# A change to a kernel

A Trainium2 kernel in raw Bass. Each change is traced through the code before it is run; then its result is given, and at the end why.

## The inputs

From the reference program:

~~~python
kernel_name = 'mk_prb_d1_jaxref_r8_938b06'
~~~

The reference program's inputs, by name, type and shape:

~~~text
L0_attn_x: float32 [16, 256, 128]
L0_attn_ln1_w: float32 [128]
L0_attn_ln1_b: float32 [128]
L0_attn_Wqk: float32 [32, 128]
L0_attn_bqk: float32 [32]
L0_attn_Wv: float32 [256, 128]
L0_attn_bv: float32 [256]
L0_attn_Wg: float32 [256, 128]
L0_attn_bg: float32 [256]
L0_attn_Wo: float32 [128, 256]
L0_attn_bo: float32 [128]
L0_attn_ln2_w: float32 [128]
L0_attn_ln2_b: float32 [128]
L0_attn_gamma: float32 [4, 32]
L0_attn_beta: float32 [4, 32]
L0_attn_pos_emb: float32 [65]
L0_ffn_W_r: float32 [128, 128]
L0_ffn_W_k: float32 [128, 128]
L0_ffn_W_v: float32 [128, 128]
L0_ffn_mu_r: float32 [128]
L0_ffn_mu_k: float32 [128]
~~~

## The kernel

This version passes the check below. Parts that the changes do not touch are left out, as marked.

~~~python
from contextlib import ExitStack
import concourse.bass as bass
from concourse import mybir
ALU = mybir.AluOpType
# ... lines 5 to 11 stand in the diff
QK = 32
E = 256
EC = E // P
GROUP = 64
HG = P // GROUP
UNIT = 512
# ... lines 18 to 30 stand in the diff
    assert x.shape[1] == SEQ and tokens % UNIT == 0 and units % 2 == 0 and units >= 4
    x_units = x.rearrange("(u b) (t p) d -> u p (b t) d", b=NB, p=P)
    out_units = out.rearrange("(u b) (t p) d -> u p (b t) d", b=NB, p=P)
    scratch = nc.dram_tensor("bias_rows", (GROUP, P), F32, kind="Internal").ap()
    with ExitStack() as ctx:
        def sb(name, shape, dt=F32):
            return ctx.enter_context(nc.sbuf_tensor(name, shape, dt))
        def sem(name):
            return ctx.enter_context(nc.semaphore(name))
        w = sb("w", [P, W_ALL])
# ... lines 41 to 55 stand in the diff
        posb = sb("posb", [2 * MAX_REL + 1, GROUP])
        biasrow = sb("biasrow", [GROUP, P])
        bias = sb("bias", [P, GROUP])
        heads = sb("heads", [P, 4 * QK])
# ... lines 60 to 66 stand in the diff
        pbias = sb("pbias", [P, EC + 1])
        X = [sb(f"X{p}", [P, NT, D]) for p in range(2)]
        st = sb("st", [P, NT, 6])
        mv = sb("mv", [P, NT, 2])
        var = sb("var", [P, 2, NT])
        rstd = sb("rstd", [P, 2, NT])
        shift1 = sb("shift1", [P, NT])
        xn = sb("xn", [P, NT, D])
        xa = sb("xa", [P, NT, D])
        xnT = sb("xnT", [P, NB, SEQ + 1])
# ... lines 77 to 82 left out
        kact = sb("kact", [P, UNIT])
        rt = sb("rt", [P, UNIT])
# ... lines 85 to 88 left out
        Z = sb("Z", [P, NB, SEQ])
# ... lines 90 to 105 left out
        ps = ctx.enter_context(nc.psum_tensor("ps", [P, 8, 512], F32))
        ident = cst[:, C_ID:C_ID + P]
        rope = cst[:, C_ROPE:C_ROPE + SEQ]
        p_lk = p_kv = p_qk = ps[:, 0, :]
        p_heads = p_k = ps[:, 1, :]
        p_r = p_o = ps[:, 2, :]
        p_att = p_v = ps[:, 3:5, :]
        p_scores = p_ffn = ps[:, 5, :]
        p_xn, p_xa = ps[:, 6, :], ps[:, 7, :]
        p_posrow = ps[0:GROUP, 3, 0:P]
        p_g = ps[:, 6:8, :]
        w_loaded, vec_loaded, cst_loaded = sem("w_loaded"), sem("vec_loaded"), sem("cst_loaded")
        brow_loaded, ln2_loaded, pos_loaded = sem("brow_loaded"), sem("ln2_loaded"), sem("pos_loaded")
# ... lines 119 to 127 stand in the diff
        xaT_done = sem("xaT_done")
        xhi_ready, xlo_ready, xnT_ready = sem("xhi_ready"), sem("xlo_ready"), sem("xnT_ready")
        step_ready, mix_ready = sem("step_ready"), sem("mix_ready")
        qk_done, s_ready, Z_ready = sem("qk_done"), sem("s_ready"), sem("Z_ready")
        heads_done, lk_done = sem("heads_done"), sem("lk_done")
        heads_ready, lk_ready = sem("heads_ready"), sem("lk_ready")
        g_done, g_ready, v_done, v_ready = sem("g_done"), sem("g_ready"), sem("v_done"), sem("v_ready")
        scores_done, a1_ready, a2_ready = sem("scores_done"), sem("a1_ready"), sem("a2_ready")
        k_done, kr_ready, kact_ready = sem("k_done"), sem("kr_ready"), sem("kact_ready")
        r_done, rt_ready = sem("r_done"), sem("rt_ready")
        ffnv_done, ffn_ready, xb_ready, rest_ready = (
            sem("ffnv_done"), sem("ffn_ready"), sem("xb_ready"), sem("rest_ready"))
        kv_done, kvh_ready, kv_ready = sem("kv_done"), sem("kvh_ready"), sem("kv_ready")
        lq_ready = sem("lq_ready")
        att_done, gated_ready, o_done = sem("att_done"), sem("gated_ready"), sem("o_done")
        stats3_ready, aggr3_ready, var3_ready, rstd3_ready, o1_ready, y_ready = (
            sem("stats3_ready"), sem("aggr3_ready"), sem("var3_ready"), sem("rstd3_ready"),
            sem("o1_ready"), sem("y_ready"))
        block = ctx.enter_context(nc.Block())
        def later(u):
            return not isinstance(u, int) or u > 0
        def pipeline(eng, first, slot, last=None):
            first()
            slot(0, 0, True)
            with eng.Fori(0, units // 2 - 1) as j:
                slot(j, 1, True)
                slot(j + 1, 0, True)
            slot(units // 2 - 1, 1, False)
            if last:
                last()
        def following(i, p):
            return (i, 1) if p == 0 else (i + 1, 0)
# ... lines 160 to 166 stand in the diff
            sp.wait_ge(biasrow_stored, 16)
            skewed = bass.AP(scratch.tensor, GROUP - 1, [[P - 1, GROUP], [1, GROUP]])
            for h in range(HG):
                sp.dma_start(bias[h * GROUP:(h + 1) * GROUP, :], skewed).then_inc(bias_loaded, 16)
            def slot(i, p, load):
                u = i * 2 + p
                if load:
                    sp.wait_ge(xa_ready, u + 1)
                    sp.wait_ge(xn_ready, u + 1)
                    sp.wait_ge(xb_ready, u + 1)
                    sp.dma_start(X[p][:], x_units[u + 2]).then_inc(x_loaded[p], 16)
                sp.wait_ge(y_ready, NT * (u + 1))
                sp.dma_start(out_units[u], Y[:]).then_inc(y_stored, 16)
            slot(0, 0, True)
            with sp.Fori(0, units // 2 - 2) as j:
                slot(j, 1, True)
                slot(j + 1, 0, True)
            slot(units // 2 - 2, 1, True)
            slot(units // 2 - 1, 0, False)
            slot(units // 2 - 1, 1, False)
            sp.wait_ge(y_stored, 16 * units)
# ... lines 188 to 194 stand in the diff
            pool.wait_ge(setup_pool, 3 + NB)
            def rstds(n):
                pool.wait_ge(var_ready, 2 * (n + 1))
                if later(n):
                    pool.wait_ge(xa_ready, n)
# ... lines 200 to 215 stand in the diff
                if later(u):
# ... lines 217 to 228 stand in the diff
                pool.wait_ge(Z_ready, u + 1)
                pool.wait_ge(heads_ready, 4 * (u + 1))
                pool.tensor_tensor(lqs[QK:2 * QK, :], hd[0:QK, :], lqs[0:QK, :].bitcast(F32),
                                   ALU.subtract).then_inc(lq_ready, 1)
                pool.wait_ge(lq_ready, u + 1)
                pool.wait_ge(ln2_loaded, 32)
                pool.wait_ge(x_loaded[p], 16 * (i + 1))
                if later(u):
                    pool.wait_ge(rest_ready, u)
                pool.tensor_tensor(xb[:], X[p][:], ln2b[:].unsqueeze(1).to_broadcast([P, NT, D]),
                                   ALU.add).then_inc(xb_ready, 1)
                if later(u):
                    rstd3s(u - 1)
                pool.wait_ge(kr_ready, u + 1)
                if later(u):
                    pool.wait_ge(ffnv_done, u)
                pool.tensor_tensor(kact[:], kr[:], kr[:], ALU.mult).then_inc(kact_ready, 1)
                pool.wait_ge(ffn_ready, u + 1)
                pool.wait_ge(xb_ready, u + 1)
                if later(u):
                    pool.wait_ge(y_ready, NT * u)
                pool.tensor_tensor(rest[:], ffn[:], xb[:].rearrange("p t d -> p (t d)"),
                                   ALU.add).then_inc(rest_ready, 1)
            def rstd3s(n):
                pool.wait_ge(var3_ready, n + 1)
                if later(n):
                    pool.wait_ge(y_ready, NT * n)
                pool.tensor_tensor(rstd3[:], var3[:], mhalf[:, 0, :], ALU.pow).then_inc(rstd3_ready, 1)
            def last():
                rstd3s(units - 1)
# ... lines 259 to 308 stand in the diff
                for t in range(NT):
                    dve.bn_stats(st[:, t, :], X[p][:, t, :]).then_inc(stats_ready, 1)
            def variances(n):
# ... lines 312 to 314 left out
                dve.tensor_scalar(var[:, 0, :], mv[:, :, 1], EPS, None, ALU.add
                                  ).then_inc(var_ready, 1)
                dve.tensor_scalar(var[:, 1, :], mv[:, :, 1], 1.0 + EPS, EPS * EPS, ALU.mult, ALU.add
                                  ).then_inc(var_ready, 1)
            def shift(n):
                dve.wait_ge(rstd_ready, n + 1)
                if later(n):
                    dve.wait_ge(xn_ready, n)
                dve.scalar_tensor_tensor(out=shift1[:], in0=mv[:, :, 0], scalar=-1.0,
# ... lines 324 to 331 stand in the diff
                                             rstd[:, 1, t:t + 1], ALU.subtract, ALU.mult)
                last.then_inc(xa_ready, 1)
            def low_part(n):
                dve.wait_ge(xhi_ready, n + 1)
                if later(n):
                    dve.wait_ge(v_done, 2 * n)
                dve.tensor_tensor(xlo[:], p_xa, xhi[:].bitcast(F32), ALU.subtract
                                  ).then_inc(xlo_ready, 1)
            def mix(dst, mu):
                dve.scalar_tensor_tensor(out=dst[:], in0=step[:], scalar=vec[:, mu:mu + 1],
                                         in1=xnT[:, :, 0:SEQ], op0=ALU.mult, op1=ALU.add
                                         ).then_inc(mix_ready, 1)
            def linear_keys(n):
                dve.wait_ge(lk_done, n + 1)
                if later(n):
                    dve.wait_ge(kv_done, n)
                dve.tensor_copy(lk[:].rearrange("p t d -> p (t d)"), p_lk[:, 0:NT * QK]
                                ).then_inc(lk_ready, 1)
            def low_kv(n):
                for b in range(NB):
                    if later(n):
                        dve.wait_ge(att_done, EC * n)
                    dve.wait_ge(kvh_ready, NB * n + b + 1)
                    dve.scalar_tensor_tensor(out=kvs[2 * QK:3 * QK, b, :],
                                             in0=p_kv[2 * b * QK:(2 * b + 1) * QK, 0:E],
                                             scalar=1.0 / SEQ, in1=kvs[0:QK, b, :].bitcast(F32),
                                             op0=ALU.mult, op1=ALU.subtract).then_inc(kv_ready, 1)
            def gate(p, n):
                for c in range(EC):
                    dve.wait_ge(g_ready, EC * n + c + 1)
                    if later(n):
                        dve.wait_ge(o_done, n)
                    dve.wait_ge(att_done, EC * n + c + 1)
                    dve.tensor_tensor(gated[:, c, :], p_att[:, c, :], g[p][:, c, :], ALU.mult
                                      ).then_inc(gated_ready, 1)
            def out_norm(n):
                dve.wait_ge(o_done, n + 1)
                for t in range(NT):
                    dve.bn_stats(st2[:, t, :], p_o[:, t * D:(t + 1) * D]).then_inc(stats3_ready, 1)
            def out_variances(n):
# ... lines 372 to 374 left out
                dve.tensor_scalar(var3[:], mv2[:, :, 1], EPS, None, ALU.add).then_inc(var3_ready, 1)
                for t in range(NT):
                    dve.scalar_tensor_tensor(out=o1[:, t, :], in0=p_o[:, t * D:(t + 1) * D],
                                             scalar=mv2[:, t, 0:1], in1=ln2w[:],
                                             op0=ALU.subtract, op1=ALU.mult).then_inc(o1_ready, 1)
            def output(n):
                dve.wait_ge(o1_ready, NT * (n + 1))
                dve.wait_ge(rest_ready, n + 1)
                if later(n):
                    dve.wait_ge(y_stored, 16 * n)
                dve.wait_ge(rstd3_ready, n + 1)
                for t in range(NT):
                    dve.scalar_tensor_tensor(out=Y[:, t, :], in0=o1[:, t, :],
                                             scalar=rstd3[:, t:t + 1], in1=rest[:, t * D:(t + 1) * D],
                                             op0=ALU.mult, op1=ALU.add).then_inc(y_ready, 1)
            def first():
# ... lines 391 to 404 stand in the diff
                    gate(1 - p, u - 1)
                if more:
                    ni, np_ = following(i, p)
                    stats(ni, np_, u + 1)
                if more:
                    dve.wait_ge(stats_ready, NT * (u + 2))
                if later(u):
                    dve.wait_ge(r_done, u)
# ... lines 413 to 427 left out
                dve.scalar_tensor_tensor(out=a1[:], scalar=1.0 / GROUP,
# ... lines 429 to 431 left out
                                         op0=ALU.mult, op1=ALU.add).then_inc(a1_ready, 1)
                linear_keys(u)
                if later(u):
                    dve.wait_ge(att_done, EC * u)
                dve.wait_ge(a1_ready, u + 1)
                for h in range(HG):
                    at = slice(h * GROUP, (h + 1) * GROUP)
                    dve.scalar_tensor_tensor(out=a2[at, :, at], in0=a1[at, :, :], scalar=0.0,
                                             in1=a1[at, :, :], op0=ALU.max, op1=ALU.mult
                                             ).then_inc(a2_ready, 1)
                if more:
                    norm_twice(np_, u + 1)
                if later(u):
                    output(u - 1)
# ... lines 446 to 451 stand in the diff
                dve.wait_ge(ffnv_done, u + 1)
                dve.scalar_tensor_tensor(out=ffn[:], in0=rt[:], scalar=1.0, in1=p_ffn,
# ... lines 454 to 460 stand in the diff
                output(n)
            pipeline(dve, first, slot, last)
        @block.scalar
        def _(act):
            act.dma_start(cst[:], consts).then_inc(cst_loaded, 16)
            act.dma_start(vec[:], vectors).then_inc(vec_loaded, 16)
            act.dma_start(pos[:], pos_emb.unsqueeze(1)).then_inc(pos_loaded, 16)
            act.dma_start(brow[:, 0:E], bv.unsqueeze(0).to_broadcast([P, E])).then_inc(brow_loaded, 16)
            act.dma_start(brow[:, E:E + D], bo.unsqueeze(0).to_broadcast([P, D])).then_inc(brow_loaded, 16)
            act.dma_start(ln2w[:], ln2_w.unsqueeze(0).to_broadcast([P, D])).then_inc(ln2_loaded, 16)
# ... lines 471 to 476 stand in the diff
                    act.wait_ge(xT_done, n)
                for t in range(NT):
                    last = act.activation(xn[:, t, :], X[p][:, t, :], ACT.Identity,
                                          bias=shift1[:, t:t + 1], scale=rstd[:, 0, t:t + 1])
                last.then_inc(xn_ready, 1)
            def high_part(n):
                if later(n):
# ... lines 484 to 494 stand in the diff
                if later(n):
                    act.wait_ge(Z_ready, n)
                act.activation(s[:], p_qk[0:2 * QK, :], ACT.Silu, bias=pbias[0:2 * QK, EC:EC + 1]
                               ).then_inc(s_ready, 1)
            def silu_gate(p, n):
                for c in range(EC):
                    act.wait_ge(g_done, EC * n + c + 1)
                    if c == 0 and later(n) and later(n - 1):
                        act.wait_ge(gated_ready, EC * (n - 1))
                    act.activation(g[p][:, c, :], p_g[:, c, :], ACT.Silu, bias=pbias[:, c:c + 1]
                                   ).then_inc(g_ready, 1)
            def move_heads(n):
                act.wait_ge(heads_done, n + 1)
                if later(n):
                    act.wait_ge(att_done, EC * n)
                act.activation(hd[:], p_heads, ACT.Identity).then_inc(heads_ready, 1)
                act.activation(k[QK:2 * QK, :], p_heads[2 * QK:3 * QK, :], ACT.Identity).then_inc(heads_ready, 1)
                for r in (0, 2):
                    act.activation(lqs[r * QK:(r + 1) * QK, :], p_heads[0:QK, :], ACT.Identity
                                   ).then_inc(heads_ready, 1)
            def silu_values(n):
                for h in range(2):
                    act.wait_ge(v_done, 2 * n + h + 1)
                    if later(n):
                        act.wait_ge(att_done, 2 * n)
# ... lines 520 to 530 stand in the diff
            def slot(i, p, more):
                u = i * 2 + p
                if more:
                    ni, np_ = following(i, p)
                    act.wait_ge(x_loaded[np_], 16 * (ni + 1))
                    norm(np_, u + 1)
                act.wait_ge(k_done, u + 1)
                if later(u):
                    act.wait_ge(kact_ready, u)
                act.activation(kr[:], p_k, ACT.Relu).then_inc(kr_ready, 1)
                act.wait_ge(r_done, u + 1)
                if later(u):
                    act.wait_ge(ffn_ready, u)
                act.activation(rt[:], p_r, ACT.Tanh, scale=0.5).then_inc(rt_ready, 1)
                act.wait_ge(kv_done, u + 1)
                if later(u):
                    act.wait_ge(att_done, EC * u)
                for b in range(NB):
                    act.activation(kvs[0:2 * QK, b, :], p_kv[2 * b * QK:2 * (b + 1) * QK, 0:E],
# ... lines 550 to 556 stand in the diff
                    silu_values(u + 1)
# ... lines 558 to 577 stand in the diff
                if later(n):
                    pe.wait_ge(g_ready, EC * n)
                pe.wait_ge(xa_ready, n + 1)
# ... lines 581 to 590 stand in the diff
                pe.matmul(dst, wlo[:, at:at + P], xhi[:], start=False, stop=False)
                return pe.matmul(dst, whi[:, at:at + P], xlo[:], start=False, stop=True)
            def project_qk(n):
                pe.wait_ge(xlo_ready, n + 1)
                if later(n):
# ... lines 596 to 602 stand in the diff
                if later(n):
                    pe.wait_ge(kr_ready, n)
                pe.wait_ge(Z_ready, n + 1)
                pe.matmul(p_heads, heads[:], Z[:].rearrange("p b n -> p (b n)"), start=True, stop=True
                          ).then_inc(heads_done, 1)
            def project_values(n):
                if later(n):
# ... lines 610 to 616 stand in the diff
                        dst = p_v[:, h, t * E:(t + 1) * E]
                        pe.matmul(dst, xhi[:, x], whi[:, wv], start=False, stop=False,
                                  skip_group_check=True)
                        pe.matmul(dst, xhi[:, x], wlo[:, wv], start=False, stop=False,
                                  skip_group_check=True)
                        last = pe.matmul(dst, xlo[:, x], whi[:, wv], start=False, stop=True,
                                         skip_group_check=True)
                    last.then_inc(v_done, 1)
            def linear_keys(n):
                for t in range(NT):
# ... lines 627 to 646 stand in the diff
                for t in range(NT):
                    for h in range(HG):
                        x = slice(t * P + h * GROUP, t * P + (h + 1) * GROUP)
                        last = pe.matmul(p_scores[h * GROUP:(h + 1) * GROUP,
# ... lines 651 to 667 stand in the diff
                    for b in range(NB):
                        for r in (2 * b, 2 * b + 1):
# ... lines 670 to 690 stand in the diff
                    for b in range(NB):
                        last = pe.matmul(p_att[:, c, b * SEQ:(b + 1) * SEQ],
                                         kvs[:, b, c * P:(c + 1) * P],
# ... lines 694 to 703 stand in the diff
                    for c in range(EC):
                        last = pe.matmul(p_o[:, tile(t)], gated[:, c, tile(t)],
# ... lines 706 to 714 stand in the diff
    half = QK // 2
    c = np.zeros((P, C_ALL), np.float32)
    c[:, C_ID:C_ID + P] = np.eye(P)
    inv = np.float32(10000.0) ** (-np.arange(half, dtype=np.float32) / np.float32(half))
    angle = np.arange(SEQ, dtype=np.float32)[None, :] * inv.astype(np.float32)[:, None]
    cos, sin = np.cos(angle.astype(np.float64)), np.sin(angle.astype(np.float64))
    table = np.concatenate([cos, cos, -sin, sin])
    c[:, C_ROPE:C_ROPE + SEQ] = np.concatenate([table, table])
# ... lines 723 to 729 stand in the diff
           L0_attn_beta, L0_attn_pos_emb, L0_ffn_W_r, L0_ffn_W_k, L0_ffn_W_v, L0_ffn_mu_r, L0_ffn_mu_k):
    import numpy as np
    import concourse.bacc as bacc
    from concourse.bass_utils import run_bass_kernel_spmd
    x = np.ascontiguousarray(L0_attn_x)
    half = QK // 2
    swap = np.r_[half:QK, 0:half]
    wo = np.asarray(L0_attn_Wo).T
    weights = np.concatenate(
        [L0_attn_Wqk.T, np.asarray(L0_attn_Wqk)[swap].T, L0_attn_Wv.T, L0_attn_Wg.T, wo[:P], wo[P:],
# ... lines 740 to 750 left out
    ins = {
# ... lines 752 to 763 left out
~~~

## The check

Each version is built for the chip and then run in the instruction-level simulator with its race detector on. The run must end, and the outputs must be finite and agree with the reference within bounds. A version can fail by a data race, a semaphore race, a deadlock, NaN or inf, wrong values, a read of memory that it has not written, or a refusal by the build. The simulator fills memory that was never written with NaN and refuses most reads of bytes that still belong to an earlier tile. The race detector takes semaphore waits and drains, with what follows from them, as order. Queue order serves between TensorE's matmuls and transposes, except in the row-tile case below; on another engine it does not order a compute instruction's write after an earlier compute instruction's read, whatever the distance. It also counts as data races, when nothing orders them, two engines on one PSUM bank and 32-partition quadrant, reads included; two matmuls from different row tiles of one tiling mode into one bank and quadrant; and two Pool instructions in which different Q7 cores both read or both write the same 16 partitions, the cores being counted from each operand's start partition. A wait on an engine's compute instruction covers its earlier compute instructions. Most reads of SBUF or PSUM bytes last written under another tensor's name are refused, padding included.

## Change 1, to the kernel above

~~~diff
--- before.py
+++ after.py
@@ -5,7 +5,6 @@
 ACT = mybir.ActivationFunctionType
 F32 = mybir.dt.float32
 F32R = mybir.dt.float32r
-BF16 = mybir.dt.bfloat16
 P = 128
 SEQ = 256
 D = 128
@@ -18,13 +17,14 @@
 NB = UNIT // SEQ
 NT = UNIT // P
 MAX_REL = 32
+WARM = 12
 EPS = 1e-5
 W_QK, W_V, W_G, W_O, W_R, W_K, W_F = 0, 64, 320, 576, 832, 960, 1088
 W_ALL = 1216
 V_LN1W, V_LN1B, V_MUR, V_MUK, V_BG, V_BQK, V_HEADS = 0, 1, 2, 3, 4, 6, 7
 V_ALL = 11
-C_ID, C_ROPE, C_HEADEYE, C_SEL, C_SPLIT = 0, 128, 384, 416, 544
-C_ALL = 547
+C_ID, C_ROPE, C_HEADEYE, C_SEL = 0, 128, 384, 416
+C_ALL = 544
 def block_kernel(nc, x, weights, vectors, bv, bo, ln2_w, ln2_b, pos_emb, consts, out):
     tokens = x.shape[0] * x.shape[1]
     units = tokens // UNIT
@@ -41,15 +41,9 @@
         vec = sb("vec", [P, V_ALL])
         cst = sb("cst", [P, C_ALL])
         brow = sb("brow", [P, E + D])
-        bhi = sb("bhi", [P, E + D], BF16)
-        bmid = sb("bmid", [P, E + D], BF16)
-        brest = sb("brest", [P, E + D])
-        brest2 = sb("brest2", [P, E + D])
-        bsum = sb("bsum", [P, E + D])
-        bsum2 = sb("bsum2", [P, E + D])
-        bv3 = sb("bv3", [P, 2, E], BF16)
-        bo3 = sb("bo3", [P, NT, D], BF16)
-        ones = sb("ones", [P, P], BF16)
+        brow2 = sb("brow2", [P, E + D], F32R)
+        spread = sb("spread", [P, P], F32R)
+        spread32 = sb("spread32", [P, P])
         ln2w = sb("ln2w", [P, D])
         ln2b = sb("ln2b", [P, D])
         pos = sb("pos", [2 * MAX_REL + 1, 1])
@@ -60,7 +54,6 @@
         mhalf = sb("mhalf", [P, 2, NT])
         table = sb("table", [P, 1])
         wf = sb("wf", [P, D])
-        wn = sb("wn", [P, W_O])
         whi = sb("whi", [P, W_O], F32R)
         wlo = sb("wlo", [P, W_O], F32R)
         ln1b_wide = sb("ln1b_wide", [P, P])
@@ -119,9 +112,13 @@
         biasrow_stored, bias_loaded = sem("biasrow_stored"), sem("bias_loaded")
         x_loaded = [sem(f"x_loaded{p}") for p in range(2)]
         y_stored = sem("y_stored")
-        setup_dve, setup_pe, setup_pool = sem("setup_dve"), sem("setup_pe"), sem("setup_pool")
-        split_step, posrow_ready, heads_built = sem("split_step"), sem("posrow_ready"), sem("heads_built")
+        w_rest_loaded, rope_loaded = sem("w_rest_loaded"), sem("rope_loaded")
+        setup_pool, spread_ready, heads_built = sem("setup_pool"), sem("spread_ready"), sem("heads_built")
+        posb_ready, posrow_done, posrow_ready = sem("posb_ready"), sem("posrow_done"), sem("posrow_ready")
+        ln1b_ready, wf_ready = sem("ln1b_ready"), sem("wf_ready")
         w_split, pbias_done, pbias_ready = sem("w_split"), sem("pbias_done"), sem("pbias_ready")
+        rowbias_done, brow_step = sem("rowbias_done"), sem("brow_step")
+        rstd_xa0_ready = sem("rstd_xa0_ready")
         stats_ready, aggr_ready, var_ready = sem("stats_ready"), sem("aggr_ready"), sem("var_ready")
         rstd_ready, shift1_ready = sem("rstd_ready"), sem("shift1_ready")
         xa_ready, xn_ready, xT_done = sem("xa_ready"), sem("xn_ready"), sem("xT_done")
@@ -160,7 +157,11 @@
         @block.sync
         def _(sp):
             sp.dma_start(X[0][:], x_units[0]).then_inc(x_loaded[0], 16)
-            sp.dma_start(w[:], weights).then_inc(w_loaded, 16)
+            sp.dma_start(w[:, 0:W_O], weights[:, 0:W_O]).then_inc(w_loaded, 16)
+            for b in range(NB):
+                sp.dma_start(Z[2 * QK:P, b, :], consts[2 * QK:P, C_ROPE:C_ROPE + SEQ]
+                             ).then_inc(rope_loaded, 16)
+            sp.dma_start(w[:, W_O:W_ALL], weights[:, W_O:W_ALL]).then_inc(w_rest_loaded, 16)
             sp.dma_start(X[1][:], x_units[1]).then_inc(x_loaded[1], 16)
             sp.wait_ge(posrow_ready, 1)
             sp.dma_start(scratch, biasrow[:]).then_inc(biasrow_stored, 16)
@@ -188,7 +189,7 @@
         @block.gpsimd
         def _(pool):
             pool.memset(mhalf[:], -0.5).then_inc(setup_pool, 1)
-            pool.memset(ones[:], 1.0).then_inc(setup_pool, 1)
+            pool.memset(spread32[:], 2.0 / P).then_inc(setup_pool, 1)
             for b in range(NB):
                 pool.memset(xnT[:, b, 0:1], 0.0).then_inc(setup_pool, 1)
             pool.memset(a2[:], 0.0).then_inc(setup_pool, 1)
@@ -200,16 +201,18 @@
                     pool.wait_ge(xn_ready, n)
                 pool.tensor_tensor(rstd[:], var[:], mhalf[:], ALU.pow).then_inc(rstd_ready, 1)
             def first():
-                rstds(0)
+                pool.wait_ge(var_ready, 2)
+                pool.tensor_tensor(rstd[:, 1, :], var[:, 1, :], mhalf[:, 1, :], ALU.pow
+                                   ).then_inc(rstd_xa0_ready, 1)
+                pool.tensor_tensor(rstd[:, 0, :], var[:, 0, :], mhalf[:, 0, :], ALU.pow
+                                   ).then_inc(rstd_ready, 1)
                 pool.wait_ge(cst_loaded, 16)
                 pool.wait_ge(vec_loaded, 16)
                 for h in range(4):
                     pool.tensor_scalar(heads[:, h * QK:(h + 1) * QK], cst[:, C_HEADEYE:C_HEADEYE + QK],
                                        vec[:, V_HEADS + h:V_HEADS + h + 1], None, ALU.mult
                                        ).then_inc(heads_built, 1)
-                for b in range(NB):
-                    pool.tensor_copy(Z[:, b, :], rope).then_inc(heads_built, 1)
-                pool.wait_ge(heads_built, 4 + NB)
+                pool.wait_ge(heads_built, 4)
             def slot(i, p, more):
                 u = i * 2 + p
                 pool.wait_ge(xnT_ready, u + 1)
@@ -217,12 +220,12 @@
                     pool.wait_ge(mix_ready, 2 * u)
                 pool.tensor_tensor(step[:], xnT[:, :, 1:SEQ + 1], xnT[:, :, 0:SEQ],
                                    ALU.subtract).then_inc(step_ready, 1)
-                pool.wait_ge(s_ready, u + 1)
-                if later(u):
+                if later(u):
+                    pool.wait_ge(s_ready, u + 1)
                     pool.wait_ge(heads_done, u)
-                pool.tensor_tensor(Z[0:2 * QK, :, :], s[:].rearrange("p (b n) -> p b n", b=NB),
-                                   rope[0:2 * QK, :].unsqueeze(1).to_broadcast([2 * QK, NB, SEQ]),
-                                   ALU.mult).then_inc(Z_ready, 1)
+                    pool.tensor_tensor(Z[0:2 * QK, :, :], s[:].rearrange("p (b n) -> p b n", b=NB),
+                                       rope[0:2 * QK, :].unsqueeze(1).to_broadcast([2 * QK, NB, SEQ]),
+                                       ALU.mult).then_inc(Z_ready, 1)
                 if more:
                     rstds(u + 1)
                 pool.wait_ge(rstd_ready, u + 2 if more else u + 1)
@@ -259,50 +262,34 @@
             pipeline(pool, first, slot, last)
         @block.vector
         def _(dve):
-            def put(ins, n):
-                ins.then_inc(split_step, 1)
-                dve.wait_ge(split_step, n)
             def split_weights():
-                dve.wait_ge(w_loaded, 16)
-                dve.tensor_scalar(wn[:], w[:, 0:W_O], vec[:, V_LN1W:V_LN1W + 1], None, ALU.mult
-                                  ).then_inc(w_split, 1)
                 dve.wait_ge(w_split, 1)
-                dve.tensor_copy(whi[:], wn[:]).then_inc(w_split, 1)
-                dve.wait_ge(w_split, 2)
-                dve.tensor_tensor(wlo[:], wn[:], whi[:].bitcast(F32), ALU.subtract
-                                  ).then_inc(w_split, 1)
+                dve.scalar_tensor_tensor(out=wlo[:], in0=w[:, 0:W_O], scalar=vec[:, V_LN1W:V_LN1W + 1],
+                                         in1=whi[:].bitcast(F32), op0=ALU.mult, op1=ALU.subtract
+                                         ).then_inc(w_split, 1)
             def column_biases():
-                dve.wait_ge(pbias_done, 2)
-                dve.tensor_tensor(pbias[:], vec[:, V_BG:V_BG + EC + 1], p_scores[:, E:E + EC + 1],
+                dve.wait_ge(pbias_done, 1)
+                dve.tensor_tensor(pbias[:], vec[:, V_BG:V_BG + EC + 1], p_scores[:, 0:EC + 1],
                                   ALU.add).then_inc(pbias_ready, 1)
             def row_biases():
                 dve.wait_ge(brow_loaded, 32)
-                put(dve.tensor_tensor(brow[:, 0:E], brow[:, 0:E], p_v[:, 1, 0:E], ALU.add), 1)
-                put(dve.tensor_copy(bhi[:], brow[:]), 2)
-                put(dve.tensor_tensor(brest[:], brow[:], bhi[:], ALU.subtract), 3)
-                put(dve.tensor_copy(bmid[:], brest[:]), 4)
-                put(dve.tensor_tensor(brest2[:], brest[:], bmid[:], ALU.subtract), 5)
-                split = cst[:, C_SPLIT:C_SPLIT + 3]
-                put(dve.tensor_scalar(bsum[:], bhi[:], split[:, 0:1], None, ALU.mult), 6)
-                put(dve.scalar_tensor_tensor(out=bsum2[:], in0=bmid[:], scalar=split[:, 1:2],
-                                             in1=bsum[:], op0=ALU.mult, op1=ALU.add), 7)
-                put(dve.scalar_tensor_tensor(out=bsum[:], in0=brest2[:], scalar=split[:, 2:3],
-                                             in1=bsum2[:], op0=ALU.mult, op1=ALU.add), 8)
-                dve.tensor_copy(bv3[:], bsum[:, 0:E].unsqueeze(1).to_broadcast([P, 2, E])
-                                ).then_inc(setup_dve, 1)
-                dve.tensor_copy(bo3[:], bsum[:, E:E + D].unsqueeze(1).to_broadcast([P, NT, D])
-                                ).then_inc(setup_dve, 1)
-                dve.tensor_scalar(wf[:], w[:, W_F:W_F + D], 0.5, None, ALU.mult).then_inc(setup_dve, 1)
+                dve.wait_ge(rowbias_done, 1)
+                dve.tensor_tensor(brow[:, 0:E], brow[:, 0:E], p_v[:, 1, 0:E], ALU.add
+                                  ).then_inc(brow_step, 1)
+                dve.wait_ge(brow_step, 1)
+                dve.tensor_copy(brow2[:], brow[:]).then_inc(brow_step, 1)
+                dve.wait_ge(brow_step, 2)
+                dve.tensor_tensor(brow2[P // 2:P, :], brow[P // 2:P, :],
+                                  brow2[P // 2:P, :].bitcast(F32), ALU.subtract
+                                  ).then_inc(brow_step, 1)
             def wide_columns():
-                dve.wait_ge(cst_loaded, 16)
-                dve.wait_ge(vec_loaded, 16)
-                dve.tensor_scalar(ln1b_wide[:], cst[:, C_ID:C_ID + P], 0.0,
-                                  vec[:, V_LN1B:V_LN1B + 1], ALU.mult, ALU.add).then_inc(setup_dve, 1)
                 dve.wait_ge(pos_loaded, 16)
                 dve.tensor_scalar(posb[:], cst[0:2 * MAX_REL + 1, C_ID:C_ID + GROUP], 0.0,
-                                  pos[:, 0:1], ALU.mult, ALU.add).then_inc(setup_dve, 1)
+                                  pos[:, 0:1], ALU.mult, ALU.add).then_inc(posb_ready, 1)
+                dve.tensor_scalar(ln1b_wide[:], cst[:, C_ID:C_ID + P], 0.0,
+                                  vec[:, V_LN1B:V_LN1B + 1], ALU.mult, ALU.add).then_inc(ln1b_ready, 1)
             def position_bias():
-                dve.wait_ge(setup_pe, 1)
+                dve.wait_ge(posrow_done, 1)
                 dve.tensor_copy(biasrow[:], p_posrow).then_inc(posrow_ready, 1)
             def stats(i, p, n):
                 dve.wait_ge(x_loaded[p], 16 * (i + 1))
@@ -324,8 +311,8 @@
                                          in1=rstd[:, 0, :], op0=ALU.mult, op1=ALU.mult
                                          ).then_inc(shift1_ready, 1)
             def norm_twice(p, n):
-                dve.wait_ge(rstd_ready, n + 1)
-                if later(n):
+                if later(n):
+                    dve.wait_ge(rstd_ready, n + 1)
                     dve.wait_ge(xaT_done, n)
                 for t in range(NT):
                     last = dve.tensor_scalar(xa[:, t, :], X[p][:, t, :], mv[:, t, 0:1],
@@ -391,14 +378,23 @@
                 stats(0, 0, 0)
                 dve.wait_ge(stats_ready, NT)
                 variances(0)
-                wide_columns()
+                dve.wait_ge(rstd_xa0_ready, 1)
                 norm_twice(0, 0)
                 shift(0)
+                dve.wait_ge(cst_loaded, 16)
+                dve.wait_ge(vec_loaded, 16)
+                wide_columns()
                 split_weights()
                 low_part(0)
                 column_biases()
                 position_bias()
                 row_biases()
+                dve.wait_ge(s_ready, 1)
+                dve.tensor_tensor(Z[0:2 * QK, :, :], s[:].rearrange("p (b n) -> p b n", b=NB),
+                                  rope[0:2 * QK, :].unsqueeze(1).to_broadcast([2 * QK, NB, SEQ]),
+                                  ALU.mult).then_inc(Z_ready, 1)
+                dve.wait_ge(w_rest_loaded, 16)
+                dve.tensor_scalar(wf[:], w[:, W_F:W_F + D], 0.5, None, ALU.mult).then_inc(wf_ready, 1)
             def slot(i, p, more):
                 u = i * 2 + p
                 if later(u):
@@ -446,6 +442,8 @@
                 if more:
                     low_part(u + 1)
                 low_kv(u)
+                if not more:
+                    gate(p, u)
                 dve.wait_ge(rt_ready, u + 1)
                 if later(u):
                     dve.wait_ge(rest_ready, u)
@@ -454,7 +452,6 @@
                                          op0=ALU.add, op1=ALU.mult).then_inc(ffn_ready, 1)
             def last():
                 n = units - 1
-                gate(n % 2, n)
                 out_norm(n)
                 dve.wait_ge(stats3_ready, NT * units)
                 out_variances(n)
@@ -471,6 +468,8 @@
             act.dma_start(ln2b[:], ln2_b.unsqueeze(0).to_broadcast([P, D])).then_inc(ln2_loaded, 16)
             act.wait_ge(setup_pool, 1)
             act.activation(table[:], mhalf[:, 0, 0:1], ACT.Silu)
+            act.wait_ge(setup_pool, 2)
+            act.activation(spread[:], spread32[:], ACT.Identity).then_inc(spread_ready, 1)
             def norm(p, n):
                 act.wait_ge(shift1_ready, n + 1)
                 if later(n):
@@ -484,11 +483,11 @@
                     act.wait_ge(v_done, 2 * n)
                 act.wait_ge(xaT_done, n + 1)
                 act.activation(xhi[:], p_xa, ACT.Identity).then_inc(xhi_ready, 1)
-            def transposed(n):
+            def transposed(n, src):
                 if later(n):
                     act.wait_ge(mix_ready, 2 * n)
                 act.wait_ge(xT_done, n + 1)
-                act.activation(xnT[:, :, 1:SEQ + 1], p_xn.rearrange("p (b n) -> p b n", b=NB),
+                act.activation(xnT[:, :, 1:SEQ + 1], src.rearrange("p (b n) -> p b n", b=NB),
                                ACT.Identity).then_inc(xnT_ready, 1)
             def silu_qk(n):
                 act.wait_ge(qk_done, n + 1)
@@ -520,11 +519,15 @@
                     act.activation(v[:, 2 * h:2 * h + 2, :].rearrange("p t e -> p (t e)"),
                                    p_v[:, h, :], ACT.Silu).then_inc(v_ready, 1)
             def first():
+                act.wait_ge(vec_loaded, 16)
+                act.wait_ge(w_loaded, 16)
+                act.activation(whi[:], w[:, 0:W_O], ACT.Identity, scale=vec[:, V_LN1W:V_LN1W + 1]
+                               ).then_inc(w_split, 1)
+                high_part(0)
                 norm(0, 0)
-                high_part(0)
-                transposed(0)
                 act.wait_ge(pbias_ready, 1)
                 silu_qk(0)
+                transposed(0, p_o)
                 silu_gate(0, 0)
                 move_heads(0)
                 silu_values(0)
@@ -550,7 +553,7 @@
                                    ACT.Identity, scale=1.0 / SEQ).then_inc(kvh_ready, 1)
                 if more:
                     high_part(u + 1)
-                    transposed(u + 1)
+                    transposed(u + 1, p_xn)
                     silu_qk(u + 1)
                     silu_gate(1 - p, u + 1)
                     move_heads(u + 1)
@@ -558,20 +561,27 @@
             pipeline(act, first, slot)
         @block.tensor
         def _(pe):
-            pe.wait_ge(cst_loaded, 16)
-            pe.wait_ge(setup_dve, 2)
-            pe.matmul(p_posrow, posb[:], cst[0:2 * MAX_REL + 1, C_SEL:C_SEL + P],
-                      start=True, stop=True).then_inc(setup_pe, 1)
-            def ln1_biases():
+            def warm_up():
+                pe.wait_ge(spread_ready, 1)
+                for _ in range(WARM):
+                    pe.matmul(p_k, spread[:], spread[:].unsqueeze(1).to_broadcast([P, NT, P]),
+                              start=True, stop=True)
+            def column_products():
+                pe.wait_ge(posb_ready, 1)
+                pe.matmul(p_posrow, posb[:], cst[0:2 * MAX_REL + 1, C_SEL:C_SEL + P],
+                          start=True, stop=True).then_inc(posrow_done, 1)
+                pe.wait_ge(vec_loaded, 16)
                 pe.wait_ge(w_loaded, 16)
                 b = vec[:, V_LN1B:V_LN1B + 1]
+                for c in range(EC):
+                    pe.matmul(p_scores[:, c:c + 1], w[:, W_G + c * P:W_G + (c + 1) * P], b,
+                              start=True, stop=True)
+                pe.matmul(p_scores[:, EC:EC + 1], w[:, W_QK:W_QK + P], b,
+                          start=True, stop=True).then_inc(pbias_done, 1)
+            def row_product():
+                pe.wait_ge(ln1b_ready, 1)
                 pe.matmul(p_v[:, 1, 0:E], ln1b_wide[:], w[:, W_V:W_V + E], start=True, stop=True
-                          ).then_inc(pbias_done, 1)
-                for c in range(EC):
-                    pe.matmul(p_scores[:, E + c:E + c + 1], w[:, W_G + c * P:W_G + (c + 1) * P], b,
-                              start=True, stop=True)
-                pe.matmul(p_scores[:, E + EC:E + EC + 1], w[:, W_QK:W_QK + P], b,
-                          start=True, stop=True).then_inc(pbias_done, 1)
+                          ).then_inc(rowbias_done, 1)
             def tile(t):
                 return slice(t * P, (t + 1) * P)
             def transposes_xa(n):
@@ -581,10 +591,10 @@
                 for t in range(NT):
                     last = pe.transpose(p_xa[:, tile(t)], xa[:, t, :], ident)
                 last.then_inc(xaT_done, 1)
-            def transposes_xn(n):
+            def transposes_xn(n, dst):
                 pe.wait_ge(xn_ready, n + 1)
                 for t in range(NT):
-                    last = pe.transpose(p_xn[:, tile(t)], xn[:, t, :], ident)
+                    last = pe.transpose(dst[:, tile(t)], xn[:, t, :], ident)
                 last.then_inc(xT_done, 1)
             def project(dst, at):
                 pe.matmul(dst, whi[:, at:at + P], xhi[:], start=True, stop=False)
@@ -596,7 +606,8 @@
                     pe.wait_ge(kv_ready, NB * n)
                 project(p_qk, W_QK).then_inc(qk_done, 1)
             def project_gate(n):
-                pe.wait_ge(xnT_ready, n + 1)
+                if later(n):
+                    pe.wait_ge(xnT_ready, n + 1)
                 for c in range(EC):
                     project(p_g[:, c, :], W_G + c * P).then_inc(g_done, 1)
             def rotary_heads(n):
@@ -610,7 +621,8 @@
                     pe.wait_ge(gated_ready, EC * n)
                 wv = slice(W_V, W_V + E)
                 for h in range(2):
-                    pe.matmul(p_v[:, h, :], ones[:], bv3[:].rearrange("p a e -> p (a e)"),
+                    pe.matmul(p_v[:, h, :], spread[:],
+                              brow2[:, 0:E].unsqueeze(1).to_broadcast([P, 2, E]),
                               start=True, stop=False, skip_group_check=True)
                     for t in range(2):
                         x = tile(2 * h + t)
@@ -627,20 +639,7 @@
                     last = pe.transpose(p_lk[:, t * QK:(t + 1) * QK], hd[3 * QK:P, tile(t)],
                                         cst[3 * QK:P, C_ID + 3 * QK:C_ID + P])
                 last.then_inc(lk_done, 1)
-            def first():
-                transposes_xa(0)
-                ln1_biases()
-                transposes_xn(0)
-                pe.wait_ge(w_split, 3)
-                project_qk(0)
-                project_gate(0)
-                pe.wait_ge(heads_built, 4 + NB)
-                rotary_heads(0)
-                pe.wait_ge(setup_pool, 3 + NB)
-                pe.wait_ge(setup_dve, 5)
-                project_values(0)
-            def slot(i, p, more):
-                u = i * 2 + p
+            def scores(u):
                 if later(u):
                     pe.wait_ge(ffn_ready, u)
                 pe.wait_ge(heads_ready, 4 * u + 2)
@@ -651,17 +650,20 @@
                                                   t * GROUP:(t + 1) * GROUP],
                                          k[QK:2 * QK, x], hd[QK:2 * QK, x], start=True, stop=True)
                 last.then_inc(scores_done, 1)
-                linear_keys(u)
+            def mix_keys(u):
+                pe.wait_ge(w_rest_loaded, 16)
                 pe.wait_ge(heads_ready, 4 * (u + 1))
                 pe.wait_ge(mix_ready, 2 * (u + 1))
                 pe.matmul(p_k, w[:, W_K:W_K + D], xk[:].rearrange("p b n -> p (b n)"),
                           start=True, stop=True).then_inc(k_done, 1)
+            def receptance(u):
                 if later(u):
                     pe.wait_ge(o1_ready, NT * u)
                 for t in range(NT):
                     last = pe.matmul(p_r[:, tile(t)], xr[:].rearrange("p b n -> p (b n)")[:, tile(t)],
                                      w[:, W_R:W_R + D], start=True, stop=True)
                 last.then_inc(r_done, 1)
+            def keys_by_values(u):
                 pe.wait_ge(v_ready, 2 * (u + 1))
                 pe.wait_ge(lk_ready, u + 1)
                 for t in range(2):
@@ -670,21 +672,13 @@
                             last = pe.matmul(p_kv[r * QK:(r + 1) * QK, 0:E], lk[:, 2 * b + t, :],
                                              v[:, 2 * b + t, :], start=(t == 0), stop=(t == 1))
                 last.then_inc(kv_done, 1)
-                if more:
-                    transposes_xa(u + 1)
+            def quadratic(u):
                 pe.wait_ge(a2_ready, HG * (u + 1))
                 for c in range(EC):
                     for t in range(NT):
                         pe.matmul(p_att[:, c, tile(t)], v[:, t, c * P:(c + 1) * P], a2[:, t, :],
                                   start=(t == 0), stop=False, skip_group_check=True)
-                pe.wait_ge(kact_ready, u + 1)
-                for t in range(NT):
-                    last = pe.matmul(p_ffn[:, tile(t)], kact[:, tile(t)], wf[:],
-                                     start=True, stop=True)
-                last.then_inc(ffnv_done, 1)
-                if more:
-                    transposes_xn(u + 1)
-                    project_qk(u + 1)
+            def linear(u):
                 pe.wait_ge(lq_ready, u + 1)
                 pe.wait_ge(kv_ready, NB * (u + 1))
                 for c in range(EC):
@@ -694,10 +688,16 @@
                                          lqs[:, b * SEQ:(b + 1) * SEQ],
                                          start=False, stop=True, skip_group_check=True)
                     last.then_inc(att_done, 1)
-                if more:
-                    project_gate(u + 1)
+            def mix_values(u):
+                pe.wait_ge(wf_ready, 1)
+                pe.wait_ge(kact_ready, u + 1)
+                for t in range(NT):
+                    last = pe.matmul(p_ffn[:, tile(t)], kact[:, tile(t)], wf[:],
+                                     start=True, stop=True)
+                last.then_inc(ffnv_done, 1)
+            def project_output(u):
                 pe.wait_ge(rt_ready, u + 1)
-                pe.matmul(p_o, ones[:], bo3[:].rearrange("p t d -> p (t d)"),
+                pe.matmul(p_o, spread[:], brow2[:, E:E + D].unsqueeze(1).to_broadcast([P, NT, D]),
                           start=True, stop=False, skip_group_check=True)
                 pe.wait_ge(gated_ready, EC * (u + 1))
                 for t in range(NT):
@@ -706,9 +706,46 @@
                                          w[:, W_O + c * D:W_O + (c + 1) * D], start=False,
                                          stop=(c == EC - 1), skip_group_check=True)
                 last.then_inc(o_done, 1)
-                if more:
+            def first():
+                warm_up()
+                pe.wait_ge(cst_loaded, 16)
+                transposes_xa(0)
+                column_products()
+                pe.wait_ge(w_split, 2)
+                project_qk(0)
+                row_product()
+                project_gate(0)
+                transposes_xn(0, p_o)
+                pe.wait_ge(heads_built, 4)
+                pe.wait_ge(rope_loaded, 16 * NB)
+                rotary_heads(0)
+                pe.wait_ge(brow_step, 3)
+                project_values(0)
+            def slot(i, p, more):
+                u = i * 2 + p
+                scores(u)
+                linear_keys(u)
+                mix_keys(u)
+                if more:
+                    receptance(u)
+                    keys_by_values(u)
+                    transposes_xa(u + 1)
+                    quadratic(u)
+                    mix_values(u)
+                    transposes_xn(u + 1, p_xn)
+                    project_qk(u + 1)
+                    linear(u)
+                    project_gate(u + 1)
+                    project_output(u)
                     rotary_heads(u + 1)
                     project_values(u + 1)
+                else:
+                    keys_by_values(u)
+                    quadratic(u)
+                    linear(u)
+                    receptance(u)
+                    mix_values(u)
+                    project_output(u)
             pipeline(pe, first, slot)
 def constants():
     import numpy as np
@@ -723,7 +760,6 @@
     c[:, C_HEADEYE:C_HEADEYE + QK] = np.tile(np.eye(QK), (4, 1))
     away = np.minimum(np.abs(np.arange(P) - (GROUP - 1)), MAX_REL)
     c[:, C_SEL:C_SEL + P] = np.arange(P)[:, None] == away[None, :]
-    c[0:3, C_SPLIT:C_SPLIT + 3] = np.eye(3)
     return c
 def kernel(L0_attn_x, L0_attn_ln1_w, L0_attn_ln1_b, L0_attn_Wqk, L0_attn_bqk, L0_attn_Wv, L0_attn_bv,
            L0_attn_Wg, L0_attn_bg, L0_attn_Wo, L0_attn_bo, L0_attn_ln2_w, L0_attn_ln2_b, L0_attn_gamma,
~~~

### Trace

1. Hunks in order.
- BF16, `bhi`…`ones`, `wn` and `C_SPLIT` go. `brow2`, `spread` (F32R), `spread32` and `WARM` arrive.
- New semaphores include `w_rest_loaded`, `rope_loaded`, `posb_ready`, `rowbias_done`, `brow_step` and `rstd_xa0_ready`.
- SP: `w` is loaded in two parts, and Z rows 64:128 come by DMA.
- Pool: memset of `spread32`; the first `rstd` in two halves; no rope copies; the first Z product leaves Pool.
- DVE: `split_weights` is one op, `row_biases` is rewritten, `first` is reordered and makes Z(0), and `gate(p, u)` moves into the last slot.
- ACT: writes `spread` and `whi`; `transposed` takes a source (bank 2 for unit 0).
- PE: `warm_up` in bank 1, `column_products` in banks 3 and 5, `row_product` in bank 4, transposes of unit 0 in bank 2, slot split into functions with a different order when `more` is false.

2. Bias arithmetic. `spread` is 2/128 = 1/64 everywhere. `brow2` holds the rounded value in partitions 0:64 and `brow` minus it in 64:128. The column sum is 64·hi/64 + 64·lo/64 = hi + lo, as wanted. `brow` is the same in every partition, because `ln1b_wide` has equal columns. The `brow_step` waits 1, 2 and 3 order the writers and PE. `project_values(0)` and the later `project_output` calls all follow that wait.

3. Is every part of `w` loaded before its read? `whi`, `wlo`, `column_products` and `row_product` read columns below W_O = 576, under `w_loaded`, directly or through `w_split`. W_K, W_R and W_O are read after `pe.wait_ge(w_rest_loaded, 16)` in `mix_keys`, which precedes them in both branches. `wf` waits for the same semaphore on DVE, and PE waits `wf_ready`.

4. Does the dropped `xnT_ready` wait in `project_gate(0)` expose bank 6 or 7? For unit 0 the xn transposes go to bank 2, so bank 6 has no reader yet. Bank 7 held `p_xa`; ACT reads it for `xhi` and DVE for `xlo`, and `project_qk(0)` waited `xlo_ready` 1, which follows `xhi_ready`. Banks 6 and 7 are free.

5. Bank 2 in unit 0: transposes, ACT read, then `receptance(0)`, which has no wait of its own for u = 0. `mix_keys(0)` waited `mix_ready` 2; that follows `step_ready`, which follows `xnT_ready`, incremented by the ACT read itself. The chain orders them. Later `receptance(u)` waits `o1_ready` NT·u.

6. Banks 3, 4 and 5 in `first`. DVE reads bank 3 (`p_posrow`) and bank 4 before `brow_step` 3, and PE's `project_values(0)` writes `p_v` only after that. The DVE read of bank 5 increments `pbias_ready`; ACT waits for it before `silu_qk`, and `scores(0)` waits a later ACT increment, `heads_ready` 2.

7. Z(0). The DMA writes partitions 64:128 and DVE 0:64; PE waits both `rope_loaded` 32 and `Z_ready` 1. Pool's later increment follows its own wait `Z_ready` ≥ 1 in slot 0, so DVE's +1 and Pool's +1 cannot be confused. Pool writes Z again after `heads_done` 1.

8. Start-up cycle? ACT: `whi`, `high_part(0)` (needs `xaT_done`), `norm`, `pbias_ready`, `silu_qk`. PE: `xa` transposes, `column_products` (needs `posb_ready`, given by `wide_columns`), `w_split` 2, `xlo_ready`, qk, `row_product`, gate, xn transposes. DVE: `split_weights` needs `w_split` 1 from ACT, `low_part` needs `xhi_ready`, then `pbias_done`, `posrow_done`, `rowbias_done`, `s_ready`. Each is produced without waiting for a later one, so `first` completes.

9. The split `rstd`: `norm_twice(0)` uses half 1 after `rstd_xa0_ready`; `shift(0)` uses half 0 after `rstd_ready` 1. Pool rewrites `rstd` for unit 1 only after `xa_ready` 1 and `xn_ready` 1.

10. Slots with `more` true. PE order: scores, linear_keys, mix_keys, receptance, keys_by_values, transposes_xa, quadratic, mix_values, transposes_xn, project_qk, linear. `r_done` comes before `linear`. ACT waits `k_done`, `r_done`, `kv_done`, then makes `kvs`; DVE `low_kv` gives `kv_ready`; PE `linear` proceeds. The slot runs for u = 0 and for middle u. `transposes_xa(u+1)` waits `g_ready` EC·(u+1) before reusing bank 7.

11. The last slot, `more` false, with units = 4 as the smallest example, so u = 3. PE order is now scores, linear_keys, mix_keys, keys_by_values, quadratic, `linear(u)`, `receptance(u)`, mix_values, project_output. Does anything before `receptance` depend on `r_done` 4?
- `linear(3)` waits `pe.wait_ge(kv_ready, NB * (u + 1))`, which is 8.
- `kv_ready` is incremented in DVE's `low_kv(3)`, two times, taking it from 6 to 8. Each waits `kvh_ready, NB * n + b + 1`, values 7 and 8.
- `kvh_ready` 7 and 8 come from ACT's slot(u = 3), in the `kvs[0:2 * QK, b, :]` loop.
- ACT's slot has, before that loop, the unconditional `act.wait_ge(r_done, u + 1)`, which is 4, then the tanh, then `kv_done`.
- `r_done` is incremented once per `receptance`, so after units 0 to 2 it is 3. The fourth increment is in `receptance(3)`, which PE issues after `linear(3)`.

12. Could ACT pass that wait otherwise? The diff's only ACT slot change is the argument of `transposed`; the `r_done` wait and the kvs loop keep their order. ACT runs its stream in order, and so does PE for a wait in front of its matmuls. The cycle is PE `linear(3)` → `kv_ready` 8 → DVE → `kvh_ready` 7 → ACT → `r_done` 4 → PE `receptance(3)`, behind `linear(3)`. No schedule opens it.

13. The DVE move of `gate(p, u)` ahead of `rt_ready` fits the new PE order, since `att_done` comes from `linear`; it sits behind `low_kv`, which is itself stuck. ACT was not reordered to match.

14. Operand forms. The matmul moving operands with a step-0 dimension, such as `spread[:].unsqueeze(1).to_broadcast([P, NT, P])`, have 512 elements for a 512-column output. The Trainium skill does not say that a step of 0 is barred there. `brow2[P // 2:P, :]` has both SBUF inputs starting at partition 64, one quadrant, so it avoids the Vector two-quadrant case.

15. Weighing. No race or unwritten read came out of the places traced in `first` or the looped slots. The cycle in the final slot is certain on every schedule: the forecast is that the kernel stops there, with PE, ACT and DVE waiting on each other. What remains open is an earlier refusal of the broadcast matmul operand, which the printed lines do not support.

Verdict before the run: it deadlocks (chance of passing: 2 in 100).

### Result

The version deadlocked.

~~~text
DeadlockException: Deadlock detected!
simulate(): machine quiescent with 30 timeline(s) still parked — deadlock:
  Core 0: DVE waits for ACT, ACT waits for PE, PE waits for DVE.
  The program has branches, so an instruction said to be still to come may never run.
  Core 0: DVE is stuck at I-680 (TensorScalarPtr, kernel.py:342): kvh_ready (Sem165) is 14 and must be >= 15. ACT I-937 (Activation, kernel.py:552) would add 1, but comes 3 inst
~~~

## Trying a fix

Steps 11 and 12 found it. DVE's `kvh_ready` 14 against 15 is their value 7 at u = 7. The message is cut after "comes 3 inst". The repair orders ACT's last slot like PE's, keeping the early `linear(u)`; moving `receptance(u)` forward would undo that.

~~~diff
--- before.py
+++ after.py
@@ -542,8 +542,11 @@
                     act.wait_ge(kact_ready, u)
                 act.activation(kr[:], p_k, ACT.Relu).then_inc(kr_ready, 1)
-                act.wait_ge(r_done, u + 1)
-                if later(u):
-                    act.wait_ge(ffn_ready, u)
-                act.activation(rt[:], p_r, ACT.Tanh, scale=0.5).then_inc(rt_ready, 1)
+                def tanh_receptance():
+                    act.wait_ge(r_done, u + 1)
+                    if later(u):
+                        act.wait_ge(ffn_ready, u)
+                    act.activation(rt[:], p_r, ACT.Tanh, scale=0.5).then_inc(rt_ready, 1)
+                if more:
+                    tanh_receptance()
                 act.wait_ge(kv_done, u + 1)
                 if later(u):
@@ -552,4 +555,6 @@
                     act.activation(kvs[0:2 * QK, b, :], p_kv[2 * b * QK:2 * (b + 1) * QK, 0:E],
                                    ACT.Identity, scale=1.0 / SEQ).then_inc(kvh_ready, 1)
+                if not more:
+                    tanh_receptance()
                 if more:
                     high_part(u + 1)
~~~

ACT's last `kvs` copies now need only `kv_done` and the earlier `att_done`, so DVE, `linear(u)` and `receptance(u)` can proceed in turn. The tanh keeps its waits, and `project_output` still waits for `rt_ready` before bank 2 is rewritten. Every semaphore total is unchanged. The remaining risk is a race or wrong value that the deadlock hid; the traced orders show none, so passing is likely. Chance of passing: 87 in 100.

The patched version passed the check.

The run passed, so the last slot completes and the check found no hidden fault; nothing was run on a chip. The patch cures the fault, giving up only the tanh's place ahead of the last `kvs` copies. "would undo that" is too strong: with `receptance(u)` moved ahead, `linear(u)` still precedes `mix_values(u)`. "need only" is false: ACT's queue first waits `k_done` and `kact_ready`.

## Why change 1 failed

The deciding waits are in the code. Each queue meets its own waits in turn, so a wait holds back every increment behind it. The starting kernel had the same ACT order. There PE's receptance block always preceded the `kv_ready` wait, and that protected it. The Trainium skill's page on debugging hangs lists unsatisfiable semaphore waits among hang causes, so a chip would hang too (not run).

The trace in hindsight. The forecast was right. Steps 11 and 12 decided it, and they hold. Step 11's four units were marked as the smallest example, and the cycle does not depend on their number. The result settles step 14's doubt about the build for this run: the version was built and reached the simulator. The orders of steps 8 and 10 are consistent with a run that went as far as unit 7, and the patched version ran to the end. Step 1's "transposes of unit 0 in bank 2" is too wide: only the `xn` transposes go there, and the `xa` ones stay in bank 7. Step 5's link from `mix_ready` back to `step_ready` lies in left-out lines; the cycle rests on printed ones.

To carry over. When one engine's work is reordered, even in only one branch, follow each wait moved ahead of an increment through the other engines' unchanged order, and ask whether any of them waits for that increment first.
